# A change to a kernel

A Trainium2 kernel in raw Bass. Each change is traced through the code before it is run; then its result is given, and at the end why.

## The inputs

From the reference program:

~~~python
kernel_name = 'mk_lm_tower_d1_tok_ids256_r4_71a524'
~~~

The reference program's inputs, by name, type and shape:

~~~text
x: int32 [32, 512]
mask_BS_i0_1: int32 [32, 512]
itok_BS_0_299: int32 [32, 512]
L0_tok_skill_w: float32 [21]
L0_tok_skill_b: float32 [21]
L0_tok_att_w: float32 [21]
L0_tok_att_b: float32 [21]
L0_tok_mast_w: float32 [22]
L0_tok_mast_b: float32 [22]
L0_tok_proj_w: float32 [64, 64]
L0_tok_proj_b: float32 [64]
L0_attn_E: float32 [64, 256]
L0_attn_Dx: float32 [256, 64]
L0_attn_Dy: float32 [256, 64]
L0_ffn_gamma: float32 [64]
L0_ffn_beta: float32 [64]
L0_ffn_Wr: float32 [64, 8]
L0_ffn_br: float32 [8]
L0_ffn_W1: float32 [8, 64, 128]
L0_ffn_b1: float32 [8, 128]
L0_ffn_W2: float32 [8, 128, 64]
L0_ffn_b2: float32 [8, 64]
~~~

## The kernel

This version passes the check below. Parts that the changes do not touch are left out, as marked.

~~~python
from contextlib import ExitStack
import numpy as np
import concourse.bass as bass
from concourse import mybir
F32 = mybir.dt.float32
F16 = mybir.dt.float16
BF16 = mybir.dt.bfloat16
I32 = mybir.dt.int32
U32 = mybir.dt.uint32
ALU = mybir.AluOpType
ACT = mybir.ActivationFunctionType
AX_X = mybir.AxisListType.X
P = 128
B, S = 32, 512
C = S // P
J = B * C
D = 64
NS = 256
NK = NS // P
E = 8
HID = 128
# ... lines 22 to 24 left out
NF = 4
# ... lines 26 to 28 left out
EPS = 1e-5
L1_EPS = 1e-12
RSQRT_SEED = float(0x5F3759DF)
OFF = [0, 512, 896, 1152]
WIDE = [S - P * sc for sc in range(C)]
CAUSAL = OFF[-1] + WIDE[-1]
# ... lines 35 to 42 stand in the diff
        self.eng, self.sem, self.base, self.n = eng, sem, base, 0
    def done(self, instruction):
        instruction.then_inc(self.sem, 1)
        self.n += 1
    def last(self):
        self.eng.wait_ge(self.sem, self.base + self.n)
def wait(eng, sem, value):
    if not isinstance(value, int) or value > 0:
        eng.wait_ge(sem, value)
def program(nc, x, r, skill_w, skill_b, att_w, att_b, mast_w, mast_b, proj_w, proj_b, Ea, Dx, Dy, gamma, beta,
            Wr, br, W1, b1, W2, b2, ident, masks, decays, out):
    with ExitStack() as ctx:
        def sb(name, shape, dt=F32):
            return ctx.enter_context(nc.sbuf_tensor(name, shape, dt))
        def sem(name):
            return ctx.enter_context(nc.semaphore(name))
        def scratch(name, shape, dt):
            return nc.dram_tensor(name, shape, dt, kind="Internal").ap()
        bank = [ctx.enter_context(nc.psum_tensor(f"bank{n}", [P, 512], F32)) for n in range(8)]
        skill_row_d = scratch("skill_row_d", (J, P), BF16)
        upd_d = scratch("upd_d", (J, 2, P), F32)
        factor_d = scratch("factor_d", (B, 2, S), F32)
        table_d = scratch("table_d", (NF, PIECES, D + NS), BF16)
        xi, ri = sb("xi", [J, P], I32), sb("ri", [J, P], I32)
        xf, rf = sb("xf", [J, P]), sb("rf", [J, P])
        ident_f, mask_sb = sb("ident_f", [P, P]), sb("mask_sb", [P, 2 * P])
        causal_f = mask_sb[:, P:2 * P]
        ident_h, ident_b = sb("ident_h", [P, P], F16), sb("ident_b", [P, P], BF16)
        upto_b = sb("upto_b", [P, P], BF16)
        dec = sb("dec", [P, 2 * C + E])
# ... lines 73 to 79 left out
        table = sb("table", [NF, D + NS])
        table_c, table_cT = sb("table_c", [NF, D]), sb("table_cT", [D, NF])
        table_m = sb("table_m", [NF, 1])
        table_p = sb("table_p", [NF, PIECES, D + NS], BF16)
# ... lines 84 to 92 stand in the diff
        w1_sb, w1g = sb("w1_sb", [D, E, HID]), sb("w1g", [D, E, HID])
        w1T = sb("w1T", [HID, E, D])
        w1_scale, w1_inv = sb("w1_scale", [HID, E]), sb("w1_inv", [HID, E])
        w1_p = sb("w1_p", [HID, 2, E, 2, D], F16)
        w1k = sb("w1k", [P, 2, E, HID], F16)
# ... lines 98 to 103 left out
        sel = sb("sel", [P, NP, P], F16)
# ... lines 105 to 110 left out
        rstd, u_scale = sb("rstd", [P, J]), sb("u_scale", [P, J])
# ... lines 112 to 118 left out
        same = sb("same", [P, 2, C * (S + P)], BF16)
        def over(array, at, *shape):
            n = int(np.prod(shape))
            flat = array.bitcast(F32)[:, at:at + n]
            return flat.rearrange("p (a b) -> p a b", a=shape[0]) if len(shape) == 2 else flat
        row_u, row_w, row_nz, row_any, row_one, row_d, row_rstd, row_zero = (
            over(skill_rows[0:B, :], n * S, S) for n in range(8))
        parts_flat = feat_parts[:].rearrange("p j n -> p (j n)")
        same_flat = same[:].rearrange("p side n -> p (side n)")
        relu_b = over(parts_flat, 0, NK, S)
# ... lines 129 to 141 stand in the diff
        xc, xc_t = sb("xc", [P, C, D]), sb("xc_t", [P, C, D])
        x_p, xT = sb("x_p", [P, C, 2 * D], F16), sb("xT", [P, S], F16)
        lg, top, top_i = sb("lg", [P, C, E]), sb("top", [P, C, E]), sb("top_i", [P, C, E], U32)
        gap, tanh_g, wgt = sb("gap", [P, C]), sb("tanh_g", [P, C]), sb("wgt", [P, 2, C])
        pick = sb("pick", [P, 2, C, E])
        w_p, wT = sb("w_p", [P, C, P], F16), sb("wT", [P, S], F16)
        wb = over(skill_rows[:], E * S, NP, S)
        hid = over(skill_rows[:], 0, E, S)
        tm = over(skill_rows[:], (E + NP) * S, NP, S)
        half, acc = over(parts_flat, 6 * S, 2, S), over(parts_flat, 8 * S, S)
# ... lines 152 to 165 left out
        parts_in, pe_parts, weights_in = sem("parts_in"), sem("pe_parts"), sem("weights_in")
# ... lines 167 to 169 left out
        feats_in, pe_featT, featT_in = sem("feats_in"), sem("pe_featT"), sem("featT_in")
        pe_h0, pe_g2 = sem("pe_h0"), sem("pe_g2")
        h0_in, sum_a, sum_v, h0_stats = sem("h0_in"), sem("sum_a"), sem("sum_v"), sem("h0_stats")
# ... lines 173 to 193 stand in the diff
        n_bank, h_bank = [mA, mB], [hA, hB]
        tp_h = tp[:, :].bitcast(F16)
# ... lines 196 to 203 stand in the diff
            return ap.unsqueeze(2).to_broadcast([ap.shape[0], ap.shape[1], n])
        def h_of(b):
            return h_all[:, bass.ds(b * C * D, C * D)].rearrange("p (c d) -> p c d", c=C)
        block = ctx.enter_context(nc.Block())
        @block.sync
        def _(sp):
            sp.dma_start(xi[:], x.rearrange("b (c p) -> (b c) p", p=P)).then_inc(ld_x, 16)
            sp.dma_start(ri[:], r.rearrange("b (c p) -> (b c) p", p=P)).then_inc(ld_x, 16)
            sp.dma_start(ident_f[:], ident).then_inc(ld_c, 16)
            sp.dma_start(mask_sb[:], masks).then_inc(ld_c, 16)
            sp.dma_start(dec[:], decays).then_inc(ld_c, 16)
            sp.dma_start(proj_sb[:], proj_w).then_inc(ld_w, 16)
            sp.dma_start(projb[:], proj_b.unsqueeze(0)).then_inc(ld_w, 16)
            sp.wait_ge(zeroed, 1)
            sp.dma_start(s4[0:D3, 0:1], skill_w.unsqueeze(1)).then_inc(ld_w, 16)
            sp.dma_start(s4[D3:2 * D3, 1:2], att_w.unsqueeze(1)).then_inc(ld_w, 16)
            sp.dma_start(s4[2 * D3:D, 2:3], mast_w.unsqueeze(1)).then_inc(ld_w, 16)
            sp.dma_start(s4[0:D3, 3:4], skill_b.unsqueeze(1)).then_inc(ld_w, 16)
            sp.dma_start(s4[D3:2 * D3, 3:4], att_b.unsqueeze(1)).then_inc(ld_w, 16)
            sp.dma_start(s4[2 * D3:D, 3:4], mast_b.unsqueeze(1)).then_inc(ld_w, 16)
# ... lines 224 to 229 left out
            for q in range(4):
                sp.dma_start(skill_rows[:, q * n:(q + 1) * n],
                             rows[:, q * n:(q + 1) * n].to_broadcast([P, n])).then_inc(ld_rows[q], 16)
# ... lines 233 to 250 left out
            def load_factor(b):
                wait(sp, dv_x, 2 * b)
# ... lines 253 to 255 left out
            def store(b):
                sp.wait_ge(dv_out, b + 1)
                sp.dma_start(out[bass.ds(b, 1)].rearrange("o (c p) d -> p (o c) d", p=P), o_sb[:]).then_inc(st_out, 16)
# ... lines 259 to 267 left out
        def _(pool):
            pool.memset(s4[:], 0.0).then_inc(zeroed, 1)
            pool.dma_start(gam2[0:D, :], gamma.unsqueeze(1)).then_inc(ld_w3, 16)
            pool.dma_start(gam2[D:P, :], gamma.unsqueeze(1)).then_inc(ld_w3, 16)
            pool.dma_start(bet[:], beta.unsqueeze(1)).then_inc(ld_w3, 16)
            pool.dma_start(wr_sb[0:D, :], Wr).then_inc(ld_w3, 16)
            pool.dma_start(wr_sb[D:P, :], Wr).then_inc(ld_w3, 16)
            pool.dma_start(br_sb[:], br.unsqueeze(0).to_broadcast([P, E])).then_inc(ld_w3, 16)
# ... lines 276 to 281 left out
            low = sel[0:2 * E, :, :].rearrange("k q (two m) -> k q two m", two=2)
# ... lines 283 to 292 left out
            def centred_input(b):
# ... lines 294 to 296 left out
                wait(pool, po_ub, b)
                pool.tensor_tensor(ub_t[:], h_of(b), wide(mean_h0[:, bass.ds(b * C, C)], D), ALU.subtract)\
                    .then_inc(po_in, 1)
# ... lines 300 to 309 stand in the diff
            def centred(b):
                pool.wait_ge(dv_h, b + 1)
                wait(pool, po_xc, b)
                pool.tensor_tensor(h_scale[:], t_h[:, 2, :], power[:], ALU.pow).then_inc(po_h_scale, 1)
                pool.tensor_tensor(xc_t[:], h_of(b), wide(h_mean[:], D), ALU.subtract).then_inc(po_xt, 1)
                wait(pool, po_xl, b)
                pool.wait_ge(po_h_scale, b + 1)
                pool.wait_ge(po_xt, b + 1)
                pool.tensor_tensor(xc[:], xc_t[:], wide(h_scale[:], D), ALU.mult).then_inc(po_xc, 1)
            def centred_low(b):
                pool.wait_ge(ac_xh, b + 1)
                pool.tensor_tensor(x_p[:, :, D:2 * D], xc[:], x_p[:, :, 0:D], ALU.subtract).then_inc(po_xl, 1)
            def add_pairs(b, n):
                pool.wait_ge(dv_tm, NP * b + 2 * n + 2)
                wait(pool, po_acc, b)
                pool.tensor_tensor(half[:, n, :], tm[:, 2 * n, :], tm[:, 2 * n + 1, :], ALU.add).then_inc(po_half, 1)
            def add_halves(b):
                pool.wait_ge(po_half, 2 * b + 2)
                wait(pool, pe_fold, b)
                pool.tensor_tensor(acc[:], half[:, 0, :], half[:, 1, :], ALU.add).then_inc(po_acc, 1)
            def turn(i, att, res, mlp, done, ahead):
                if done:
                    add_pairs(i - 3, 1)
                if res:
                    z_scale(i - 1)
                if done:
                    add_halves(i - 3)
                if res:
# ... lines 338 to 345 stand in the diff
                    weighted_input(i + 1)
                if mlp:
                    add_pairs(i - 2, 0)
# ... lines 349 to 353 left out
            with pool.Fori(0, B // 2 - 2) as two:
                turn(2 * two + 3, True, True, True, True, True)
                turn(2 * two + 4, True, True, True, True, True)
# ... lines 357 to 362 left out
        def _(act):
            act.dma_start(w1_sb[:], W1.rearrange("e d h -> d e h")).then_inc(ld_w2, 16)
            act.dma_start(b1_sb[:], b1).then_inc(ld_w2, 16)
            act.dma_start(dy_sb[:], Dy.rearrange("(k p) d -> p k d", p=P)).then_inc(ld_w2, 16)
            act.dma_start(e_sb[:], Ea).then_inc(ld_w2, 16)
            act.dma_start(w2_sb[:], W2.rearrange("e h d -> h e d")).then_inc(ld_w2, 16)
            act.dma_start(b2_sb[:], b2.rearrange("(q two) d -> q (two d)", two=2)).then_inc(ld_w2, 16)
            act.wait_ge(ld_c, 48)
            act.activation(tanh_g[:], dec[:, 0:C], ACT.Gelu)
            def group(g, side):
                act.wait_ge(pe_h0, g + 1)
                act.activation(h_all[:, bass.ds(g * GROUP * D, GROUP * D)], h0_bank[side][:, :], ACT.Copy)\
                   .then_inc(h0_in, 1)
                for n in range(GROUP // 2 - 1):
                    act.wait_ge(pe_g2, (GROUP // 2) * g + n + 1)
                    for k in range(2):
                        pre = bank[2 + n][:, k * NS:(k + 1) * NS]
                        act.activation(pre, pre, ACT.Relu,
                                       accum_out=upd_sum[:, bass.ds(g * GROUP + 2 * n + k, 1)]).then_inc(sum_a, 1)
            with act.Fori(0, NG // 2) as pair:
                group(2 * pair, 0)
                group(2 * pair + 1, 1)
            def off_diagonal(b, sc):
                act.wait_ge(dv_diag, C * b + sc + 1)
# ... lines 387 to 400 stand in the diff
                act.activation(x_p[:, :, 0:D], xc[:], ACT.Copy).then_inc(ac_xh, 1)
            def centred_T(b):
                act.wait_ge(pe_xT, b + 1)
                wait(act, pe_hid, E * b)
                wait(act, pe_lg, b)
                act.activation(xT[:], tp_h[:, 0:S], ACT.Copy).then_inc(ac_xT, 1)
# ... lines 407 to 414 left out
            def weights_T(b):
                act.wait_ge(pe_wT2, b + 1)
                wait(act, pe_wb, NP * b)
                act.activation(wT[:], ly_w[:, :], ACT.Copy).then_inc(ac_wT, 1)
            def weights_wide(b, q):
                act.wait_ge(pe_wb, NP * b + q + 1)
                wait(act, dv_tm, NP * b - NP + q + 1)
                act.activation(wb[:, q, :], tp[:, :], ACT.Copy).then_inc(ac_wb, 1)
# ... lines 423 to 429 stand in the diff
                    off_diagonal(i, 0)
                if mlp:
                    tanh(k)
                if att:
                    off_diagonal(i, 1)
                if mlp:
                    gelu(k, 0)
                if mlp:
                    gelu(k, 1)
                if att:
# ... lines 440 to 461 stand in the diff
                    centred_T(r)
                if att:
                    z_copy(i)
            act.wait_ge(weights_in, 1)
# ... lines 466 to 468 left out
            with act.Fori(0, B // 2 - 2) as two:
                turn(2 * two + 3, True, True, True, True, True)
                turn(2 * two + 4, True, True, True, True, True)
# ... lines 472 to 475 left out
        def _(dve):
            s = Steps(dve, dve_set)
            def op(instruction):
                s.done(instruction)
                s.last()
            def rsqrt(y, v, t, chain):
                chain.done(dve.tensor_scalar(y.bitcast(I32), v.bitcast(I32), -0.5, RSQRT_SEED, ALU.mult, ALU.add))
# ... lines 483 to 506 left out
            dve.tensor_copy(ident_h[:], ident_f[:]).then_inc(ids_ready, 1)
            dve.tensor_copy(ident_b[:], ident_f[:]).then_inc(ids_ready, 1)
# ... lines 509 to 521 left out
            dve.tensor_tensor(right_parts[:, :, 3], feat_t[:], right_parts[:, :, 2], ALU.subtract).then_inc(tok_in, 1)
# ... lines 523 to 527 left out
            op(dve.tensor_reduce(table_m[:], table[:, 0:D], AX_X, ALU.add))
            op(dve.tensor_scalar(table_m[:], table_m[:], 1.0 / D, None, ALU.mult))
            dve.tensor_scalar(table_c[:], table[:, 0:D], table_m[:, 0:1], None, ALU.subtract).then_inc(tab_c_in, 1)
# ... lines 531 to 533 left out
            op(dve.tensor_copy(table[:, D:D + NS], bank[3][0:NF, P:P + NS]))
            op(dve.tensor_copy(table_p[:, 0, :], table[:]))
            op(dve.tensor_tensor(table_r[:], table[:], table_p[:, 0, :], ALU.subtract))
            op(dve.tensor_copy(table_p[:, 1, :], table_r[:]))
            op(dve.tensor_tensor(table_r[:], table_r[:], table_p[:, 1, :], ALU.subtract))
# ... lines 539 to 543 left out
            dve.tensor_scalar(bet_wide[:], bet_wide[:], bet[:, 0:1], None, ALU.add).then_inc(wide_beta, 1)
            op(dve.tensor_scalar(wr_g[:], wr_sb[:], gam2[:, 0:1], None, ALU.mult))
            op(dve.tensor_copy(wr_p[:, 0, :], wr_g[:]))
            op(dve.tensor_tensor(wr_r[:], wr_g[:], wr_p[:, 0, :], ALU.subtract))
            op(dve.tensor_copy(wr_p[:, 1, :], wr_r[:]))
            op(dve.tensor_tensor(wr_p[:, 2, :], wr_r[:], wr_p[:, 1, :], ALU.subtract))
            def power_of_two(scale, inverse):
# ... lines 551 to 563 stand in the diff
            op(dve.tensor_tensor(b1T[:], b1T[:], bank[5][:, 0:E], ALU.add))
            op(dve.tensor_tensor(br_sb[:], br_sb[:], bank[5][:, E:2 * E], ALU.add))
            w1T_ps = bank[6][:, :].rearrange("h (e d) -> h e d", e=E)
            op(dve.tensor_reduce(w1_scale[:], w1T_ps, AX_X, ALU.max, apply_absolute_value=True))
            power_of_two(w1_scale[:], w1_inv[:])
            op(dve.tensor_tensor(w1T[:], w1T_ps, wide(w1_inv[:], D), ALU.mult))
            op(dve.tensor_copy(w1_p[:, 0, :, 0, :], w1T[:]))
            op(dve.tensor_copy(w1_p[:, 0, :, 1, :], w1T[:]))
            op(dve.tensor_tensor(w1_p[:, 1, :, 0, :], w1T[:], w1_p[:, 0, :, 0, :], ALU.subtract))
            dve.tensor_copy(w1_p[:, 1, :, 1, :], w1_p[:, 1, :, 0, :]).then_inc(parts_in, 1)
            op(dve.tensor_copy(eT[:].rearrange("p k d -> p (k d)"), bank[5][:, P:2 * P]))
# ... lines 575 to 585 stand in the diff
                    dve.tensor_scalar(same[:, side, sc * (S + P):(sc + 1) * S],
                                      skill_rows[:, bass.ds(b * S + sc * P, WIDE[sc])],
                                      skill_T[:, bass.ds(b * C + sc, 1)], None, ALU.is_equal).then_inc(same_raw, 1)
                dve.wait_ge(same_raw, C * (b + 1))
                own = same[:, side, :].rearrange("p (c w) -> p c w", c=C)[:, :, 0:P]
                dve.tensor_tensor(own, own, upto_b[:].unsqueeze(1).to_broadcast([P, C, P]), ALU.mult)\
# ... lines 592 to 613 left out
            def cut(source):
                for piece in range(PIECES):
                    at = feat_parts[:, :, NF * piece:NF * (piece + 1)].rearrange("p j f -> p f j")
# ... lines 617 to 630 left out
            def group(g, side):
                dve.wait_ge(h0_in, g + 1)
                wait(dve, h0_stats, g - 1)
                for n in range(GROUP):
                    dve.bn_stats(stat_g[:, side, n, :], h0_bank[side][:, n * D:(n + 1) * D]).then_inc(h0_bn, 1)
                dve.wait_ge(pe_g2, (GROUP // 2) * (g + 1))
                for k in range(2):
                    at = g * GROUP + GROUP - 2 + k
                    pre = bank[5][:, k * NS:(k + 1) * NS]
                    dve.tensor_scalar(pre, pre, 0.0, None, ALU.max, ALU.add,
                                      accum_out=upd_sum[:, bass.ds(at, 1)]).then_inc(sum_v, 1)
                dve.wait_ge(h0_bn, GROUP * (g + 1))
                dve.tensor_copy(stat_h0[:, bass.ds(g * GROUP, GROUP), :], stat_g[:, side]).then_inc(h0_stats, 1)
# ... lines 644 to 669 left out
            dve.tensor_copy(upd_T[:].rearrange("j two p -> j (two p)"), bank[1][:, 0:2 * P]).then_inc(updT_in, 1)
# ... lines 671 to 694 left out
            def scan(b):
                dve.wait_ge(ld_factor, 16 * (b + 1))
                wait(dve, pe_s, C * b)
                wait(dve, dv_y, NK * b)
                for k in range(NK):
                    dve.wait_ge(pe_pre, NK * b + k + 1)
                    dve.scalar_tensor_tensor(relu_b[:, k, :], n_bank[k][:, :], 0.0, factor[:, 1, :], ALU.max, ALU.mult)\
                       .then_inc(dv_relu, 1)
                for k in range(NK):
                    dve.wait_ge(dv_relu, NK * b + k + 1)
                    dve.tensor_tensor_scan(xs[:, k, :], factor[:, 0, :], relu_b[:, k, :], 0.0, ALU.mult, ALU.add)\
                       .then_inc(dv_x, 1)
            def diagonal(b, sc):
                dve.wait_ge(pe_s, C * b + sc + 1)
                wait(dve, pe_a, b)
                dve.tensor_tensor(pm[:, OFF[sc]:OFF[sc] + P], n_bank[sc % 2][:, 0:P], causal_f, ALU.mult)\
                   .then_inc(dv_diag, 1)
            def finish(b):
                dve.wait_ge(pe_fold, b + 1)
                wait(dve, st_out, 16 * b)
                dve.tensor_tensor(o_sb[:], ly_y.rearrange("p (c d) -> p c d", c=C), h_of(b), ALU.add)\
                   .then_inc(dv_out, 1)
# ... lines 717 to 742 stand in the diff
                dve.scalar_tensor_tensor(ys[:, k, :], n_bank[k][:, :], 0.0, xs[:, k, :], ALU.max, ALU.mult)\
                   .then_inc(dv_y, 1)
            def z_stats(b, s):
                dve.wait_ge(ac_z, b + 1)
                for c in range(C):
                    s.done(dve.bn_stats(st_z[:, c, :], z_sb[:, c, :]))
# ... lines 749 to 763 stand in the diff
                    h = h_all[:, bass.ds(b * C * D + c * D, D)]
                    s.done(dve.scalar_tensor_tensor(h, z_sb[:, c, :], t_z[:, 3, c:c + 1], h, ALU.mult, ALU.add))
            def h_stats(b, s):
                s.last()
                dve.nop().then_inc(dv_passed, 1)
                for c in range(C):
                    s.done(dve.bn_stats(st_h[:, c, :], h_all[:, bass.ds(b * C * D + c * D, D)]))
            def h_halves(b, s):
                s.last()
                wait(dve, po_xc, b)
                halves(st_h, t_h[:, 0, :], t_h[:, 1, :], s)
                s.done(dve.tensor_tensor(t_h[:, 3, :], st_h[:, :, 1], st_h[:, :, 4], ALU.add))
            def h_parts(b, s):
# ... lines 777 to 779 left out
                s.done(dve.tensor_scalar(w, w, (1.0 + EPS) / D, EPS * EPS, ALU.mult, ALU.add))
                s.done(dve.tensor_scalar(h_mean[:], t_h[:, 3, :], 0.5, None, ALU.mult))
            def h_var(b, s):
                s.last()
                dve.scalar_tensor_tensor(t_h[:, 2, :], t_h[:, 0, :], 1.0 + EPS, t_h[:, 1, :], ALU.mult, ALU.add)\
                   .then_inc(dv_h, 1)
# ... lines 786 to 797 left out
            def which(b, s):
                s.last()
                dve.tensor_tensor(gap[:], top[:, :, 0], top[:, :, 1], ALU.subtract).then_inc(dv_gap, 1)
# ... lines 801 to 807 left out
            def softmax(b, s):
                dve.wait_ge(ac_tanh, b + 1)
                s.done(dve.tensor_scalar(wgt[:, 0, :], tanh_g[:], 0.5, 0.5, ALU.mult, ALU.add))
                s.done(dve.tensor_scalar(wgt[:, 1, :], tanh_g[:], -0.5, 0.5, ALU.mult, ALU.add))
            def place(b, s):
                s.last()
                s.done(dve.tensor_tensor(pick[:].rearrange("p k c e -> p (k c) e"),
                                         pick[:].rearrange("p k c e -> p (k c) e"),
                                         wide(wgt[:].rearrange("p k c -> p (k c)"), E), ALU.mult))
            def merge(b, s):
                s.last()
                s.done(dve.tensor_tensor(pick[:, 0], pick[:, 0], pick[:, 1], ALU.add))
# ... lines 820 to 825 left out
            def weight_low(b, s):
                s.last()
                dve.tensor_tensor(w_p[:, :, E:2 * E], pick[:, 0], w_p[:, :, 0:E], ALU.subtract).then_inc(dv_w, 1)
            def weigh(b, q):
                dve.wait_ge(pe_zz, NP * b + q + 1)
                dve.wait_ge(ac_wb, NP * b + q + 1)
                wait(dve, po_acc, b)
                dve.scalar_tensor_tensor(tm[:, q, :], zb[:, :], b2_pair[:, q:q + 1], wb[:, q, :], ALU.add, ALU.mult)\
# ... lines 834 to 840 stand in the diff
                    if mlp:
                        of_router(k, m)
                    if res:
                        of_norm(r, n)
                if att:
                    diagonal(i, 0)
                if mlp:
                    which(k, m)
                if res:
                    z_var(r, n)
                if mlp:
                    one_hot(k, m)
                if att:
                    diagonal(i, 1)
                if mlp:
                    softmax(k, m)
                if res:
                    residual(r, n)
                if mlp:
                    place(k, m)
                if att:
                    diagonal(i, 2)
                if res:
                    h_stats(r, n)
                if mlp:
                    merge(k, m)
                if att:
                    diagonal(i, 3)
                if res:
                    h_halves(r, n)
                if mlp:
                    weight_high(k, m)
                if res:
                    h_parts(r, n)
                if mlp:
# ... lines 876 to 899 stand in the diff
            turn(2, True, True, True, False, True)
            with dve.Fori(0, B // 2 - 2) as two:
                turn(2 * two + 3, True, True, True, True, True)
                turn(2 * two + 4, True, True, True, True, True)
# ... lines 904 to 908 left out
        def _(pe):
            pe.wait_ge(ld_c, 48)
            pe.wait_ge(ints_f, 2)
            pe.transpose(bank[1][:, 0:P], xf[:], ident_f[:])
            pe.transpose(bank[1][:, P:2 * P], rf[:], ident_f[:]).then_inc(pe_tok_T, 1)
            pe.wait_ge(ld_w, 16 * 9)
            pe.transpose(bank[2][0:D, 0:D], proj_sb[:], ident_f[0:D, 0:D])
            for k in range(NK):
                last = pe.transpose(bank[2][0:D, D + k * P:D + (k + 1) * P], dx_sb[:, k, :], ident_f[:])
# ... lines 918 to 923 left out
            pe.transpose(bank[3][0:D, D:D + NF], table_c[:], ident_f[0:NF, 0:NF]).then_inc(pe_tabT, 1)
            pe.wait_ge(tabT_in, 1)
            pe.matmul(bank[3][0:NF, P:P + NS], table_cT[:], dxT[:], start=True, stop=True).then_inc(pe_g, 1)
# ... lines 927 to 930 left out
                pe.matmul(bank[5][:, e:e + 1], w1_sb[:, e, :], bet[:], start=True, stop=True)
            pe.matmul(bank[5][:, E:2 * E], bet_wide[:], wr_sb[0:D, :], start=True, stop=True)
            pe.transpose(bank[5][:, 16:24], b1_sb[:], ident_f[0:E, 0:E])
# ... lines 934 to 939 stand in the diff
            last.then_inc(pe_bias, 1)
# ... lines 941 to 952 stand in the diff
                for tc in range(C):
                    for sc in range(tc + 1):
                        at = sc * S + P * tc
                        last = pe.matmul(bank[0][:, bass.ds((b * C + tc) * 4, 4)], same[:, side, at:at + P],
                                         right_parts[:, bass.ds(b * C + sc, 1), :].rearrange("p o k -> p (o k)"),
                                         start=(sc == 0), stop=(sc == tc))
# ... lines 959 to 963 left out
            def features(g, side):
                wait(pe, featT_in, g - 1)
                for n in range(GROUP):
                    last = pe.transpose(feat_bank[side][:, :].bitcast(BF16)[:, n * P:(n + 1) * P],
                                        feat_parts[:, bass.ds(g * GROUP + n, 1), :].rearrange("p o k -> p (o k)"),
                                        ident_b[:])
                last.then_inc(pe_featT, 1)
            def group(g, side):
                pe.wait_ge(featT_in, g + 1)
                wait(pe, h0_bn, GROUP * (g - 1))
                for n in range(GROUP):
                    last = pe.matmul(h0_bank[side][:, n * D:(n + 1) * D], feat_k[:, bass.ds((g * GROUP + n) * P, P)],
# ... lines 976 to 989 left out
            pe.wait_ge(weights_in, 1)
# ... lines 991 to 1005 left out
            pe.transpose(bank[1][:, 0:P], upd_sum[:], ident_f[:])
            pe.transpose(bank[1][:, P:2 * P], rstd[:], ident_f[:]).then_inc(pe_updT, 1)
            def update(b):
                for k in range(NK):
                    wait(pe, dv_y, NK * b + (k + 1 - NK))
                    pe.matmul(n_bank[k][:, :], table_k[:, D + k * P:D + (k + 1) * P],
                              feat_k[:, bass.ds(b * S, S)], start=True, stop=True).then_inc(pe_pre, 1)
            def scores(b, sc):
                if sc == 0:
                    pe.wait_ge(dv_x, NK * (b + 1))
                if sc >= 2:
                    pe.wait_ge(dv_diag, C * b + sc - 1)
                    pe.wait_ge(ac_off, (C - 1) * b + sc - 1)
                for k in range(NK):
                    last = pe.matmul(n_bank[sc % 2][:, 0:WIDE[sc]], xs[:, k, sc * P:(sc + 1) * P],
                                     xs[:, k, sc * P:S], start=(k == 0), stop=(k == NK - 1))
                last.then_inc(pe_s, 1)
# ... lines 1023 to 1056 stand in the diff
            def centred_T(b):
                pe.wait_ge(po_xl, b + 1)
                wait(pe, ac_wb, NP * b)
# ... lines 1060 to 1072 stand in the diff
                                     wr_p[:].rearrange("p k e -> p (k e)"), start=True, stop=True)
                last.then_inc(pe_lg, 1)
            def hidden(b, e):
                pe.wait_ge(ac_xT, b + 1)
                wait(pe, ac_gelu, E * b + e - 1)
                pe.matmul(h_bank[e % 2][:, :], w1k[:, 0, e, :], xT[:], start=True, stop=False)
                pe.matmul(h_bank[e % 2][:, :], w1k[:, 1, e, :], xT[:], start=False, stop=True).then_inc(pe_hid, 1)
            def expert_out(b, q):
                pe.wait_ge(ac_gelu, E * b + 2 * q + 2)
                wait(pe, dv_tm, NP * b + q)
                pe.matmul(zb[0:D, :], w2_sb[:, 2 * q, :], hid[:, 2 * q, :], start=True, stop=True)
                pe.matmul(zb[D:P, :], w2_sb[:, 2 * q + 1, :], hid[:, 2 * q + 1, :], start=True, stop=True)\
                  .then_inc(pe_zz, 1)
            def weights_T(b):
                pe.wait_ge(dv_w, b + 1)
                wait(pe, dv_out, b - 1)
                for c in range(C):
                    last = pe.transpose(ly_w[:, c * P:(c + 1) * P], w_p[:, c, :], ident_h[:])
                last.then_inc(pe_wT2, 1)
            def weights_wide(b, q):
                if q == 0:
                    pe.wait_ge(ac_wT, b + 1)
                wait(pe, ac_wb, NP * b + q)
                pe.matmul(tp[:, :], sel[:, q, :], wT[:], start=True, stop=True).then_inc(pe_wb, 1)
            def fold(b):
                pe.wait_ge(po_acc, b + 1)
                if isinstance(b, int):
                    pe.wait_ge(ac_wT, min(b + 2, B))
                else:
                    pe.wait_ge(ac_wT, b + 2)
# ... lines 1103 to 1106 left out
            def turn(i, att, res, mlp, done, ahead):
                r, k = i - 1, i - 2
                if att:
                    scores(i, 0)
                if mlp:
                    hidden(k, 0)
                if att:
                    scores(i, 1)
                if mlp:
                    hidden(k, 1)
                if att:
                    scores(i, 2)
                    scores(i, 3)
                if mlp:
                    hidden(k, 2)
                if att:
                    values(i)
                if mlp:
# ... lines 1125 to 1151 stand in the diff
                    centred_T(r)
                if att:
                    z_out(i, range(C // 2, C))
# ... lines 1155 to 1161 stand in the diff
            turn(0, True, False, False, False, True)
            turn(1, True, True, False, False, True)
            turn(2, True, True, True, False, True)
            with pe.Fori(0, B // 2 - 2) as two:
                turn(2 * two + 3, True, True, True, True, True)
                turn(2 * two + 4, True, True, True, True, True)
# ... lines 1168 to 1174 left out
def constants():
    row, col = np.arange(P)[:, None], np.arange(P)[None, :]
    t = (np.arange(P)[:, None] + P * np.arange(C)[None, :]).astype(np.float64)
    decays = np.concatenate([DECAY ** (-1.0 - t), EPS * DECAY ** (-2.0 * t), np.tile(np.arange(E), (P, 1))], axis=1)
# ... lines 1179 to 1196 left out
~~~

## The check

Each version is built for the chip and then run in the instruction-level simulator with its race detector on. The run must end, and the outputs must be finite and agree with the reference within bounds. A version can fail by a data race, a semaphore race, a deadlock, NaN or inf, wrong values, a read of memory that it has not written, or a refusal by the build. The simulator fills memory that was never written with NaN and refuses most reads of bytes that still belong to an earlier tile.

## Change 1, to the kernel above

~~~diff
--- before.py
+++ after.py
@@ -35,8 +35,7 @@
 GROUP = 8
 NG = J // GROUP
 EXP_MASK = 0x7F800000
-N_ATT = 12
-N_RES = 22
+N_RES = 23
 N_MLP = 16
 class Steps:
     def __init__(self, eng, sem, base=0):
@@ -84,9 +83,7 @@
         table_r = sb("table_r", [NF, D + NS])
         table_k = sb("table_k", [P, D + NS], BF16)
         dx_sb, dxT = sb("dx_sb", [P, NK, D]), sb("dxT", [D, NS])
-        dy_sb, dy_scale = sb("dy_sb", [P, NK, D]), sb("dy_scale", [P, 2 * NK])
-        dy_p = sb("dy_p", [P, 2, NK, 2, D], F16)
-        dyT = sb("dyT", [P, 2, NS], F16)
+        dy_sb, dyT = sb("dy_sb", [P, NK, D]), sb("dyT", [P, P])
         e_sb, eT, e_mean = sb("e_sb", [D, NS]), sb("eT", [P, NK, D]), sb("e_mean", [P, NK])
         gam2, bet = sb("gam2", [P, 1]), sb("bet", [D, 1])
         bet_wide = sb("bet_wide", [D, P])
@@ -129,13 +126,12 @@
         factor = over(same_flat, 0, 2, S)
         xs = over(parts_flat, 2 * S, NK, S)
         pm = over(parts_flat, 9 * S, CAUSAL)
-        ub, ub_t = over(same_flat, 2 * S, C, D), over(same_flat, 2 * S + C * D, C, D)
-        st_a, t_a = sb("st_a", [P, C, 6]), sb("t_a", [P, 4, C])
-        an = sb("an", [P, C, D])
-        a_p, aT = sb("a_p", [P, C, 2 * D], F16), sb("aT", [P, S], F16)
+        ub, ub_t = over(same_flat, 2 * S, C, 2 * D), over(same_flat, 2 * S + 2 * C * D, C, D)
+        aT, a_sq, ones_d = sb("aT", [P, S]), sb("a_sq", [P, S]), sb("ones_d", [P, 1])
         ys = over(parts_flat, 4 * S, NK, S)
         power = sb("power", [P, C])
-        z_sb = over(same_flat, 2 * S + 2 * C * D, C, D)
+        zv_sb, eps_a = sb("zv_sb", [P, C * D + C]), sb("eps_a", [P, C])
+        z_sb, var_a = zv_sb[:, 0:C * D].rearrange("p (c d) -> p c d", c=C), zv_sb[:, C * D:C * D + C]
         st_z, t_z = sb("st_z", [P, C, 6]), sb("t_z", [P, 4, C])
         st_h, t_h = sb("st_h", [P, C, 6]), sb("t_h", [P, 4, C])
         h_mean, h_scale = sb("h_mean", [P, C]), sb("h_scale", [P, C])
@@ -173,21 +169,21 @@
         h0_bn, parts_zeroed = sem("h0_bn"), sem("parts_zeroed")
         upd_in, pe_updT, updT_in = sem("upd_in"), sem("pe_updT"), sem("updT_in")
         factors_in, scales_in = sem("factors_in"), sem("scales_in")
-        pe_pre, pe_s, pe_a, pe_aT, pe_y, pe_z = (sem("pe_pre"), sem("pe_s"), sem("pe_a"), sem("pe_aT"), sem("pe_y"),
-                                                 sem("pe_z"))
+        pe_pre, pe_s, pe_a, pe_y, pe_var, pe_z = (sem("pe_pre"), sem("pe_s"), sem("pe_a"), sem("pe_y"), sem("pe_var"),
+                                                  sem("pe_z"))
         pe_xT, pe_lg, pe_hid, pe_zz, pe_wT2, pe_wb, pe_fold = (
             sem("pe_xT"), sem("pe_lg"), sem("pe_hid"), sem("pe_zz"), sem("pe_wT2"), sem("pe_wb"), sem("pe_fold"))
-        ac_off, ac_ah, ac_aT, ac_xh, ac_xT = sem("ac_off"), sem("ac_ah"), sem("ac_aT"), sem("ac_xh"), sem("ac_xT")
+        ac_off, ac_aT, ac_sq, ac_xh, ac_xT = sem("ac_off"), sem("ac_aT"), sem("ac_sq"), sem("ac_xh"), sem("ac_xT")
         ac_gelu, ac_tanh, ac_wT, ac_wb = sem("ac_gelu"), sem("ac_tanh"), sem("ac_wT"), sem("ac_wb")
         ac_z = sem("ac_z")
-        dv_x, dv_diag, dv_an, dv_y, dv_h = sem("dv_x"), sem("dv_diag"), sem("dv_an"), sem("dv_y"), sem("dv_h")
+        dv_x, dv_diag, dv_y, dv_h = sem("dv_x"), sem("dv_diag"), sem("dv_y"), sem("dv_h")
         dv_relu = sem("dv_relu")
         dv_gap, dv_w, dv_tm, dv_out, dv_lg = sem("dv_gap"), sem("dv_w"), sem("dv_tm"), sem("dv_out"), sem("dv_lg")
         dv_var_z = sem("dv_var_z")
-        att_steps, res_steps, mlp_steps = sem("att_steps"), sem("res_steps"), sem("mlp_steps")
+        res_steps, mlp_steps = sem("res_steps"), sem("mlp_steps")
         pool_steps = sem("pool_steps")
         dv_passed = sem("dv_passed")
-        po_in, po_ub, po_al, po_xt, po_xc = sem("po_in"), sem("po_ub"), sem("po_al"), sem("po_xt"), sem("po_xc")
+        po_in, po_ub, po_xt, po_xc = sem("po_in"), sem("po_ub"), sem("po_xt"), sem("po_xc")
         po_xl, po_half, po_acc = sem("po_xl"), sem("po_half"), sem("po_acc")
         po_z_scale, po_h_scale = sem("po_z_scale"), sem("po_h_scale")
         mA, mB, tp, az, hA, hB, zb, ly = bank
@@ -196,8 +192,7 @@
         ly_lg = ly[:, 0:C * PIECES * E]
         ly_w = ly[:, 256:512].bitcast(F16)
         ly_y = ly[:, 256:512]
-        az_a = az[:, 0:C * D].rearrange("p (c d) -> p c d", c=C)
-        az_z = az[:, C * D:2 * C * D].rearrange("p (c d) -> p c d", c=C)
+        az_zv = az[:, 0:C * D + C]
         feat_bank, h0_bank = [bank[0], bank[6]], [bank[1], bank[7]]
         counts = bank[0][:, :].rearrange("p (j k) -> p j k", k=4)
         def wide(ap, n):
@@ -300,10 +295,10 @@
             def weighted_input(b):
                 wait(pool, pe_a, b)
                 pool.wait_ge(po_in, b + 1)
-                pool.tensor_tensor(ub[:], ub_t[:], wide(u_scale[:, bass.ds(b * C, C)], D), ALU.mult).then_inc(po_ub, 1)
-            def attn_low(b):
-                pool.wait_ge(ac_ah, b + 1)
-                pool.tensor_tensor(a_p[:, :, D:2 * D], an[:], a_p[:, :, 0:D], ALU.subtract).then_inc(po_al, 1)
+                pool.tensor_tensor(ub.rearrange("p c (two d) -> p c two d", two=2),
+                                   ub_t.unsqueeze(2).to_broadcast([P, C, 2, D]),
+                                   u_scale[:, bass.ds(b * C, C)].unsqueeze(2).unsqueeze(3).to_broadcast([P, C, 2, D]),
+                                   ALU.mult).then_inc(po_ub, 1)
             def z_scale(b):
                 pool.wait_ge(dv_var_z, b + 1)
                 pool.tensor_tensor(t_z[:, 3, :], t_z[:, 2, :], power[:], ALU.pow).then_inc(po_z_scale, 1)
@@ -338,8 +333,6 @@
                     centred(i - 1)
                 if ahead:
                     centred_input(i + 1)
-                if att:
-                    attn_low(i)
                 if res:
                     centred_low(i - 1)
                 if ahead:
@@ -387,14 +380,13 @@
                 wait(act, pe_a, b)
                 act.activation(pm[:, OFF[sc] + P:OFF[sc] + WIDE[sc]], n_bank[sc % 2][:, P:WIDE[sc]], ACT.Copy)\
                    .then_inc(ac_off, 1)
-            def attn_high(b):
-                act.wait_ge(dv_an, b + 1)
-                wait(act, pe_aT, b)
-                act.activation(a_p[:, :, 0:D], an[:], ACT.Copy).then_inc(ac_ah, 1)
             def attn_T(b):
-                act.wait_ge(pe_aT, b + 1)
+                act.wait_ge(pe_a, b + 1)
                 wait(act, pe_y, NK * b)
-                act.activation(aT[:], ly_w[:, :], ACT.Copy).then_inc(ac_aT, 1)
+                act.activation(aT[:], az[:, :], ACT.Copy).then_inc(ac_aT, 1)
+            def attn_square(b):
+                wait(act, pe_var, b)
+                act.activation(a_sq[:], az[:, :], ACT.Square).then_inc(ac_sq, 1)
             def centred_high(b):
                 act.wait_ge(po_xc, b + 1)
                 wait(act, pe_xT, b)
@@ -423,7 +415,7 @@
             def z_copy(b):
                 act.wait_ge(pe_z, b + 1)
                 wait(act, dv_h, b)
-                act.activation(z_sb[:], az_z, ACT.Copy).then_inc(ac_z, 1)
+                act.activation(zv_sb[:], az_zv, ACT.Copy).then_inc(ac_z, 1)
             def turn(i, att, res, mlp, done, ahead):
                 r, k = i - 1, i - 2
                 if att:
@@ -440,22 +432,23 @@
                     off_diagonal(i, 2)
                 if mlp:
                     gelu(k, 2)
+                if att:
+                    attn_T(i)
+                if mlp:
                     weights_T(k)
                     gelu(k, 3)
+                if att:
+                    attn_square(i)
+                if mlp:
                     weights_wide(k, 0)
-                if att:
-                    attn_high(i)
                 if res:
                     centred_high(r)
                 if mlp:
                     weights_wide(k, 1)
                     gelu(k, 4)
-                if att:
-                    attn_T(i)
-                if mlp:
                     gelu(k, 5)
+                    weights_wide(k, 2)
                     gelu(k, 6)
-                    weights_wide(k, 2)
                     gelu(k, 7)
                     weights_wide(k, 3)
                 if res:
@@ -551,13 +544,7 @@
                 op(dve.tensor_scalar(scale, scale, 1e-30, None, ALU.max))
                 op(dve.tensor_scalar(scale.bitcast(I32), scale.bitcast(I32), EXP_MASK, None, ALU.bitwise_and))
                 op(dve.reciprocal(inverse, scale))
-            op(dve.tensor_reduce(dy_scale[:, 0:NK], dy_sb[:], AX_X, ALU.max, apply_absolute_value=True))
-            power_of_two(dy_scale[:, 0:NK], dy_scale[:, NK:2 * NK])
-            op(dve.tensor_tensor(dy_sb[:], dy_sb[:], wide(dy_scale[:, NK:2 * NK], D), ALU.mult))
-            op(dve.tensor_copy(dy_p[:, 0, :, 0, :], dy_sb[:]))
-            op(dve.tensor_copy(dy_p[:, 0, :, 1, :], dy_sb[:]))
-            op(dve.tensor_tensor(dy_p[:, 1, :, 0, :], dy_sb[:], dy_p[:, 0, :, 0, :], ALU.subtract))
-            op(dve.tensor_copy(dy_p[:, 1, :, 1, :], dy_p[:, 1, :, 0, :]))
+            op(dve.memset(ones_d[:], 0.5 / D))
             dve.wait_ge(pe_bias, 1)
             op(dve.tensor_copy(b1T[:], bank[5][:, 16:24]))
             op(dve.tensor_copy(b2_pair[:], bank[5][:, 24:24 + NP]))
@@ -575,11 +562,10 @@
             op(dve.tensor_reduce(e_mean[:], eT[:], AX_X, ALU.add))
             op(dve.tensor_scalar(e_mean[:], e_mean[:], 1.0 / D, None, ALU.mult))
             op(dve.tensor_tensor(eT[:], eT[:], wide(e_mean[:], D), ALU.subtract))
-            op(dve.tensor_tensor(eT[:], eT[:], wide(dy_scale[:, 0:NK], D), ALU.mult))
+            op(dve.tensor_copy(dyT[:], bank[4][:, 0:P]))
             dve.wait_ge(pe_parts, 1)
             op(dve.tensor_copy(w1k[:, 0].rearrange("p e h -> p (e h)"), bank[2][:, :].bitcast(F16)))
-            op(dve.tensor_copy(w1k[:, 1].rearrange("p e h -> p (e h)"), bank[3][:, :].bitcast(F16)))
-            dve.tensor_copy(dyT[:].rearrange("p k n -> p (k n)"), bank[4][:, 0:NS].bitcast(F16)).then_inc(weights_in, 1)
+            dve.tensor_copy(w1k[:, 1].rearrange("p e h -> p (e h)"), bank[3][:, :].bitcast(F16)).then_inc(weights_in, 1)
             def equal(b, side):
                 wait(dve, pe_counts, b - 1)
                 for sc in range(C):
@@ -717,26 +703,6 @@
             def halves(st, t, w, s):
                 s.done(dve.tensor_tensor(t, st[:, :, 1], st[:, :, 4], ALU.subtract))
                 s.done(dve.tensor_tensor(w, st[:, :, 2], st[:, :, 5], ALU.add))
-            def attn_scale(b, s):
-                t, v, q, w = t_a[:, 0, :], t_a[:, 1, :], t_a[:, 2, :], t_a[:, 3, :]
-                dve.wait_ge(pe_a, b + 1)
-                for c in range(C):
-                    s.done(dve.bn_stats(st_a[:, c, :], az_a[:, c, :]))
-                s.last()
-                halves(st_a, t, w, s)
-                s.last()
-                s.done(dve.scalar_tensor_tensor(t, t, 0.25, t, ALU.mult, ALU.mult))
-                s.done(dve.scalar_tensor_tensor(w, w, 1.0 / D, dec[:, C:2 * C], ALU.mult, ALU.add))
-                s.last()
-                s.done(dve.tensor_tensor(v, t, w, ALU.add))
-                s.last()
-                s.done(dve.tensor_scalar(q.bitcast(I32), v.bitcast(I32), -0.5, RSQRT_SEED, ALU.mult, ALU.add))
-                s.last()
-                wait(dve, po_al, b)
-                dve.tensor_tensor(an[:], az_a, wide(q, D), ALU.mult).then_inc(dv_an, 1)
-                s.done(dve.tensor_tensor(t, q, q, ALU.mult))
-                s.last()
-                s.done(dve.scalar_tensor_tensor(v, t, EPS, v, ALU.mult, ALU.mult))
             def gate(b, k):
                 dve.wait_ge(pe_y, NK * b + k + 1)
                 wait(dve, pe_z, b)
@@ -749,15 +715,15 @@
             def z_halves(b, s):
                 s.last()
                 halves(st_z, t_z[:, 0, :], t_z[:, 1, :], s)
+                s.done(dve.tensor_tensor(eps_a[:], var_a, dec[:, C:2 * C], ALU.add))
             def z_parts(b, s):
                 s.last()
-                dve.wait_ge(att_steps, N_ATT * (b + 1))
                 t, w = t_z[:, 0, :], t_z[:, 1, :]
                 s.done(dve.scalar_tensor_tensor(t, t, 0.25, t, ALU.mult, ALU.mult))
-                s.done(dve.scalar_tensor_tensor(w, w, 1.0 / D, t_a[:, 1, :], ALU.mult, ALU.add))
+                s.done(dve.scalar_tensor_tensor(w, w, 1.0 / (D * EPS), eps_a[:], ALU.mult, ALU.add))
             def z_var(b, s):
                 s.last()
-                dve.tensor_tensor(t_z[:, 2, :], t_z[:, 0, :], t_z[:, 1, :], ALU.add).then_inc(dv_var_z, 1)
+                dve.scalar_tensor_tensor(t_z[:, 2, :], t_z[:, 1, :], EPS, t_z[:, 0, :], ALU.mult, ALU.add).then_inc(dv_var_z, 1)
             def residual(b, s):
                 dve.wait_ge(po_z_scale, b + 1)
                 for c in range(C):
@@ -834,7 +800,6 @@
                    .then_inc(dv_tm, 1)
             def turn(i, att, res, mlp, done, ahead):
                 r, k = i - 1, i - 2
-                a = Steps(dve, att_steps, N_ATT * i)
                 n = Steps(dve, res_steps, N_RES * r)
                 m = Steps(dve, mlp_steps, N_MLP * k)
                 for of_router, of_norm in ((logit_sum, z_stats), (logit_bias, z_halves), (largest, z_parts)):
@@ -876,24 +841,21 @@
                     weight_low(k, m)
                 if res:
                     h_var(r, n)
-                if att:
-                    attn_scale(i, a)
                 if mlp:
                     weigh(k, 0)
+                if att:
+                    gate(i, 0)
+                    gate(i, 1)
                 if done:
                     finish(i - 3)
                 if mlp:
                     weigh(k, 1)
-                if att:
-                    gate(i, 0)
-                    gate(i, 1)
-                if mlp:
-                    weigh(k, 2)
                 if ahead:
                     scan(i + 1)
                 if mlp:
+                    weigh(k, 2)
                     weigh(k, 3)
-                assert a.n in (0, N_ATT) and n.n in (0, N_RES) and m.n in (0, N_MLP), (a.n, n.n, m.n)
+                assert n.n in (0, N_RES) and m.n in (0, N_MLP), (n.n, m.n)
             scan(0)
             turn(0, True, False, False, False, True)
             turn(1, True, True, False, False, True)
@@ -934,6 +896,7 @@
             pe.transpose(bank[5][:, 24:24 + NP], b2_sb[:], ident_f[0:NP, 0:NP])
             for k in range(NK):
                 pe.transpose(bank[5][:, P + k * D:P + (k + 1) * D], e_sb[:, k * P:(k + 1) * P], ident_f[0:D, 0:D])
+            pe.transpose(bank[4][:, 0:P], dy_sb[:].rearrange("p k d -> p (k d)"), ident_f[:])
             pe.wait_ge(gammas_in, 1)
             for e in range(E):
                 last = pe.transpose(bank[6][:, e * D:(e + 1) * D], w1g[:, e, :], ident_f[0:D, 0:D])
@@ -941,12 +904,8 @@
             pe.wait_ge(parts_in, 1)
             for part in range(2):
                 for e in range(E):
-                    pe.transpose(bank[2 + part][:, :].bitcast(F16)[:, e * P:(e + 1) * P],
-                                 w1_p[:, part, e].rearrange("h u d -> h (u d)"), ident_h[:])
-                for k in range(NK):
-                    at = (part * NK + k) * P
-                    last = pe.transpose(bank[4][:, :].bitcast(F16)[:, at:at + P],
-                                        dy_p[:, part, k].rearrange("n u d -> n (u d)"), ident_h[:])
+                    last = pe.transpose(bank[2 + part][:, :].bitcast(F16)[:, e * P:(e + 1) * P],
+                                        w1_p[:, part, e].rearrange("h u d -> h (u d)"), ident_h[:])
             last.then_inc(pe_parts, 1)
             def count(b, side):
                 pe.wait_ge(same_in, b + 1)
@@ -1023,34 +982,29 @@
             def values(b):
                 pe.wait_ge(po_ub, b + 1)
                 wait(pe, ac_z, b)
-                for tc in range(C):
-                    pe.wait_ge(dv_diag, C * b + tc + 1)
-                    if tc:
-                        pe.wait_ge(ac_off, (C - 1) * b + tc)
-                    for sc in range(tc + 1):
-                        at = OFF[sc] + P * (tc - sc)
-                        last = pe.matmul(az[:, tc * D:(tc + 1) * D], pm[:, at:at + P], ub[:, sc, :],
-                                         start=(sc == 0), stop=(sc == tc))
+                for sc in range(C):
+                    pe.wait_ge(dv_diag, C * b + sc + 1)
+                    if sc < C - 1:
+                        pe.wait_ge(ac_off, (C - 1) * b + sc + 1)
+                    last = pe.matmul(az[:, sc * P:S], ub[:, sc, :], pm[:, OFF[sc]:OFF[sc] + WIDE[sc]],
+                                     start=(sc == 0), stop=(sc == C - 1))
                 last.then_inc(pe_a, 1)
-            def attn_T(b):
-                pe.wait_ge(po_al, b + 1)
-                pe.wait_ge(ac_ah, b + 1)
-                wait(pe, ac_wT, b - 1)
-                wait(pe, dv_out, b - 2)
-                for c in range(C):
-                    last = pe.transpose(ly_w[:, c * P:(c + 1) * P], a_p[:, c, :], ident_h[:])
-                last.then_inc(pe_aT, 1)
             def y_core(b):
                 pe.wait_ge(ac_aT, b + 1)
                 for k in range(NK):
-                    pe.matmul(n_bank[k][:, :], dyT[:, 0, k * P:(k + 1) * P], aT[:], start=True, stop=False)
-                    pe.matmul(n_bank[k][:, :], dyT[:, 1, k * P:(k + 1) * P], aT[:], start=False, stop=True)\
+                    pe.matmul(n_bank[k][:, :], dyT[k * D:(k + 1) * D, :], aT[k * D:(k + 1) * D, :], start=True, stop=True)\
                       .then_inc(pe_y, 1)
+            def attn_var(b):
+                pe.wait_ge(ac_sq, b + 1)
+                for c in range(C):
+                    last = pe.matmul(az[:, C * D + c:C * D + c + 1], a_sq[:, c * P:(c + 1) * P], ones_d[:],
+                                     start=True, stop=True)
+                last.then_inc(pe_var, 1)
             def z_out(b, chunks):
                 pe.wait_ge(dv_y, NK * (b + 1))
                 for c in chunks:
                     for k in range(NK):
-                        last = pe.matmul(az[:, (C + c) * D:(C + c + 1) * D], ys[:, k, c * P:(c + 1) * P], eT[:, k, :],
+                        last = pe.matmul(az[:, c * D:(c + 1) * D], ys[:, k, c * P:(c + 1) * P], eT[:, k, :],
                                          start=(k == 0), stop=(k == NK - 1))
                 if c == C - 1:
                     last.then_inc(pe_z, 1)
@@ -1060,13 +1014,10 @@
                 for c in range(C):
                     last = pe.transpose(tp_h[:, c * P:(c + 1) * P], x_p[:, c, :], ident_h[:])
                 last.then_inc(pe_xT, 1)
-            def logits(b, att):
+            def logits(b):
                 pe.wait_ge(ac_xT, b + 1)
-                if att:
-                    pe.wait_ge(ac_aT, b + 2)
-                else:
-                    pe.wait_ge(ac_wT, b)
-                    pe.wait_ge(dv_out, b - 1)
+                wait(pe, ac_wT, b)
+                wait(pe, dv_out, b - 1)
                 n = PIECES * E
                 for c in range(C):
                     last = pe.matmul(ly[:, c * n:(c + 1) * n], xT[:, c * P:(c + 1) * P],
@@ -1125,27 +1076,29 @@
                     weights_T(k)
                     hidden(k, 3)
                     expert_out(k, 0)
+                if att:
+                    y_core(i)
+                if mlp:
                     weights_wide(k, 0)
                 if done:
                     fold(i - 3)
                 if mlp:
                     hidden(k, 4)
                     weights_wide(k, 1)
+                if att:
+                    attn_var(i)
+                if mlp:
                     hidden(k, 5)
-                if att:
-                    attn_T(i)
-                if mlp:
                     expert_out(k, 1)
-                    hidden(k, 6)
-                if att:
-                    y_core(i)
                 if mlp:
                     weights_wide(k, 2)
-                    hidden(k, 7)
-                    expert_out(k, 2)
-                    weights_wide(k, 3)
                 if ahead:
                     update(i + 1)
+                if mlp:
+                    hidden(k, 6)
+                    hidden(k, 7)
+                    weights_wide(k, 3)
+                    expert_out(k, 2)
                 if att:
                     z_out(i, range(0, C // 2))
                 if res:
@@ -1155,7 +1108,7 @@
                 if mlp:
                     expert_out(k, 3)
                 if res:
-                    logits(r, att)
+                    logits(r)
             pe.wait_ge(sel_ready, 1)
             pe.wait_ge(updT_in, 1)
             update(0)
~~~

### Trace

1. Hunks in order.
- Constants: `N_ATT` goes, `N_RES` 22→23.
- SBUF: `dy_scale`, `dy_p` go; `dyT` becomes [P,P] F32.
- `ub` becomes C×2D, `ub_t` moves; `st_a`, `t_a`, `an`, `a_p` go. `aT` is F32; `a_sq`, `ones_d`, `zv_sb`, `eps_a` are new.
- Semaphores: `pe_aT`, `ac_ah`, `dv_an`, `po_al`, `att_steps` go; `pe_var`, `ac_sq` come.
- Bank az: one 512-column a, later z in 0:256 and variance in 256:260.
- Pool: a doubled `ub` write; `attn_low` goes.
- ACT: `attn_T` reads az, `attn_square` is new, `z_copy` takes 260 columns; turn reordered.
- DVE: `ones_d`, a `dyT` copy, `attn_scale` gone, `eps_a`, a new z_parts/z_var; turn reordered.
- PE: dy transpose into bank[4], new `values`, `y_core`, `attn_var`, `z_out` columns, `logits` waits; turn reordered.

2. Overlays. `same_flat` has 2·4·640 bf16 = 2560 fp32 words. factor is 0..1024, ub 1024..1536, ub_t 1536..1792. The old z_sb was at 1536..1792 and now has its own tensor. The overlays of `same_flat` do not overlap. SBUF growth is 5668 − 5296 = 372 bytes before padding, which is small.

3. Pool write of `ub`: output [P,4,2,64], inputs with zero steps at `unsqueeze(2)` and `unsqueeze(2).unsqueeze(3)`. That is partition plus three free dims, all SBUF, so it is legal. `wait(pool, pe_a, b)` covers the old readers, and po_ub covers `ub_t` reuse.

4. `values`. Is each column block summed correctly? sc=0 writes az[:,0:512] with start. sc=1 adds to 128:512, sc=2 to 256:512, sc=3 to 384:512. WIDE = 512, 384, 256, 128 matches each slice, and OFF = 0, 512, 896, 1152. Block tc gets sc=0..tc. By the Trainium skill's PSUM page, the first matmul sets bits on all 512 columns and later ones add; stop has no effect on hardware. Waits: dv_diag 4b+sc+1, ac_off 3b+sc+1 for sc<3; sc=3 has only a diagonal block. The output is aT with rows 0:64 and 64:128 equal, because `ub` is doubled.

5. `y_core`. dy_sb as "p (k d)" transposed puts Dy_k^T at partitions 64k..64k+63. The matmul takes `dyT[k*D:(k+1)*D, :]` with `aT[k*D:(k+1)*D, :]`, both starting at 0 or 64 with K=64. The two row tiles may overlap; do they share a bank? k=0 goes to mA, k=1 to mB, so no. The prior readers of mA/mB were waited for in `values` (dv_diag 4b+4, ac_off 3b+3).

6. `dyT` setup. The transpose into bank[4] precedes the w1g transposes whose last increments pe_bias; matmuls complete in order, so the DVE wait on pe_bias covers the copy. The dy_sb load shares ld_w2 with e_sb, b1 and b2, which the adjacent transposes read; that wait is in left-out lines. bank[4] is next used by the group stage, and `pe.wait_ge(weights_in, 1)` stands in between. weights_in follows the dyT copy and the `ones_d` memset, each closed by `op`.

7. Bank az per turn b. Could PE overwrite a while ACT reads? attn_T waits pe_a b+1, attn_square follows in ACT's FIFO queue, and `attn_var` waits `ac_sq, b + 1` before writing 256:260. `z_out` comes later on PE, writing 0:256. `z_copy` waits pe_z, which follows pe_var in PE order, so all 260 columns are written. `values(b+1)` waits ac_z b+1. DVE no longer reads az. `a_sq` reuse is closed by `wait(act, pe_var, b)`, aT reuse by `pe_y, NK*b`.
The start=True of attn_var clears the bank's bits, but a has been consumed; z groups then open and close one by one.

8. Arithmetic. The row sum of a² is counted twice by the doubling, and ones_d = 0.5/D gives mean a². The old code took the variance about the mean; the input is `h - mean_h0` for block inputs, so a is zero-mean over D and the two agree. Old: z from a·q, with eps term EPS·v·q². Without q, everything is divided by q², giving var z + EPS·v, v = var_a + dec. New: w/(D·EPS) + eps_a, times EPS, plus t = w/D + EPS·v + t. Correct. Relu is positively homogeneous, and dropping dy_scale from both Dy and eT cancels. Range: v existed in fp32 before; the extra 1/EPS factor is 1e5. DECAY is in left-out lines; nothing printed suggests overflow.

9. Steps count. z_stats 4, z_halves 3, z_parts 2, residual 4, h_stats 4, h_halves 3, leaving 3 for h_parts, which the old total of 22 also requires. 23 holds. `z_parts` opens with `s.last()`, so eps_a is complete. var_a is read after z_stats' wait on ac_z. zv_sb reuse waits dv_h b, issued after residual and z_halves of b−1.

10. Bank ly. PE turn i: weights_T(i−2) waits dv_w i−1 (so the logits of i−2 have been read) and dv_out i−3. fold(i−3) waits ac_wT i−1. logits(i−1) waits ac_wT i−1 and dv_out i−2, so finish(i−3) is done. i=1: both skipped, nobody reads ly. i=2: ac_wT≥1 comes from weights_T(0) of the same turn. i=3: dv_out≥1 from finish(0) of the same turn. i=32: ac_wT≥31, dv_out≥30, both from that turn. The removed `ac_aT` wait guarded only a use of ly that is gone.

11. Deadlock in a middle turn, k=i−2. ACT attn_T needs values(i), which needs diagonal 3 and off 2, both earlier than it. PE expert_out 0 needs gelu 1; y_core needs attn_T. wide1 needs ACT wide0; attn_var needs attn_square; hidden 5 needs gelu 3. ACT centred_high needs Pool centred, from h_var, before weigh 0 on DVE. PE expert 1 needs weigh 0, which needs expert 0 and wide0: met. PE wide2 needs ACT wide1. update(i+1) needs both gates, which need y_core and sit after weigh 0.
PE hidden 6 and 7 need gelu 4 and 5, which ACT does before wide2. PE wide3 needs ACT wide2, whose pe_wb 4k+3 is met. expert 2 needs weigh 1: finish(i−3) needs fold, already issued. expert 3 needs weigh 2, behind scan(i+1), which needs update(i+1), already issued, and factors after dv_x 2(i+1). centred_T needs ACT wide3, which needs gelu 7 and pe_wb 4k+4. All met.

12. Moved scan and update. update k waits dv_y 2i+k+1, so gate k has read its bank. scan waits pe_s 4(i+1) and dv_y 2(i+1), protecting xs. tp: centred_T(r) waits ac_wb 4(i−1), all wides of k.

13. Turns 0 and 1: values(0) waits po_ub 1, ac_z skipped; attn_square and attn_var run under `att` alone and counts start at 1. Nothing refers to the removed semaphores in the printed lines.

14. Forecast: no fault was found. The riskiest access is attn_var and z_out overwriting parts of az that held a; `pe.wait_ge(ac_sq, b + 1)` closes it. Remaining risk lies in left-out waits and the fp32 range of the unnormalised values. A pass is expected.

Verdict before the run: it passes the check (chance of passing: 84 in 100).

### Result

The version passed the check. It also gave the right result on a Trainium2 chip.

## Why change 1 passed

A near version deadlocked:

~~~text
DeadlockException: Deadlock detected!
simulate(): machine quiescent with 15 timeline(s) still parked — deadlock:
  Core 0: PE waits for ACT, ACT waits for PE.
  The program has branches, so an instruction said to be still to come may never run.
  Core 0: PE is stuck at I-3706 (Matmult, kernel.py:1015): ac_wb (Sem181) is 3 and must be >= 4. ACT I-647 (Activation, kernel.py:414) would add 1, but comes 1 instruction after I-645, where ACT is stuck; 20 more instructions would add to it.
[cut]
~~~

From that version to this one:

~~~diff
--- before.py
+++ after.py
@@ -448,6 +448,6 @@
                     gelu(k, 4)
                     gelu(k, 5)
+                    weights_wide(k, 2)
                     gelu(k, 6)
-                    weights_wide(k, 2)
                     gelu(k, 7)
                     weights_wide(k, 3)
@@ -1091,20 +1091,20 @@
                     hidden(k, 5)
                     expert_out(k, 1)
+                if mlp:
+                    weights_wide(k, 2)
                 if ahead:
                     update(i + 1)
                 if mlp:
                     hidden(k, 6)
-                    weights_wide(k, 2)
+                    hidden(k, 7)
+                    weights_wide(k, 3)
+                    expert_out(k, 2)
                 if att:
                     z_out(i, range(0, C // 2))
                 if res:
                     centred_T(r)
-                if mlp:
-                    hidden(k, 7)
-                    expert_out(k, 2)
                 if att:
                     z_out(i, range(C // 2, C))
                 if mlp:
-                    weights_wide(k, 3)
                     expert_out(k, 3)
                 if res:
~~~

The easiest place to break was the PE order in `turn`. PE issues in program order, and `centred_T(r)` opens with `wait(pe, ac_wb, NP * b)`. With r = k + 1 this asks for 4(k + 1), which is all four `weights_wide` copies of k on ACT.

The near version placed `centred_T(r)` before `hidden(k, 7)` and `weights_wide(k, 3)`. In turn i = 2, with k = 0 and r = 1, PE needs `ac_wb` at 4 and has 3, exactly as the message says. The missing increment is ACT's `weights_wide(0, 3)`, one instruction after the place where ACT is parked. That place is likely `gelu(0, 7)`, waiting for `hidden(0, 7)`; the message does not name its wait. Even past it, `weights_wide(0, 3)` on ACT needs `pe_wb` from the PE matmul that also came later.

Here `hidden(k, 7)` and `weights_wide(k, 3)` stand before `centred_T(r)`. Of the `ac_gelu` counts `hidden(k, 7)` needs only gelu 5 (its `ac_xT` wait is already met at `hidden(k, 0)`), and PE's `weights_wide(k, 3)` needs `ac_wb` 4k + 3, so ACT can reach its fourth copy. The deciding rule is the code's waits set against PE program order, confirmed by the message. The reordered ACT line is not needed to break this cycle (by the waits; not run).

The trace in hindsight. The forecast was right. Step 11 decided it: it walks hidden 6 and 7 to gelu 4 and 5 and wide3 to ACT wide2, and closes centred_T on gelu 7 and `pe_wb` 4k+4. Step 12 gives the matching wait, 4(i−1). The recounts hold: 5668 − 5296 = 372 bytes, 20 + 3 = 23 steps, and the `ly` waits at turns 2, 3 and 32. Step 14 ranked the `az` overwrite as riskiest, whereas the near run broke in the turn order. Steps 6, 8 and 9 leaned on left-out lines (the ld_w2 wait, DECAY, one step of `h_parts`). The pass settles the fp32 range for the test's inputs; the separate chip result was also right.

To carry over. When a software-pipelined turn is reordered, take each wait on a cumulative count, such as `ac_wb` at 4(k + 1), and check that every instruction of the waiting engine on which the last increment depends is issued before the wait.
